# A change to a kernel

A Trainium2 kernel in Tile for eight cores. Each change is traced through the code before it is run; then its result is given, and at the end why.

## The inputs

From the reference program:

~~~python
kernel_name = 'mk_prb_d1_jaxref_r8_dfd5ea'
~~~

The reference program's inputs, by name, type and shape, before any split over the cores:

~~~text
L0_attn_hidden_states: bfloat16 [1, 2048, 128]
L0_attn_Wq: bfloat16 [128, 1024]
L0_attn_Wk: bfloat16 [128, 1024]
L0_attn_Wv: bfloat16 [128, 1024]
L0_attn_Wo: bfloat16 [1024, 128]
L0_attn_rel_emb: bfloat16 [32, 16]
L0_ffn_router_w: bfloat16 [128, 14]
L0_ffn_w1: bfloat16 [14, 128, 256]
L0_ffn_b1: bfloat16 [14, 256]
L0_ffn_w2: bfloat16 [14, 256, 128]
L0_ffn_b2: bfloat16 [14, 128]
~~~

## The kernel

This version passes the check below. Lines that stand in the diff are not repeated here, as marked.

~~~python
# ... lines 1 to 17 stand in the diff
def _bucket(rel):
    n = abs(rel)
    starts = [0, 1, 2, 3, 4, 5, 6, 7, 8, 12, 16, 23, 32, 46, 64, 91]
# ... lines 21 to 30 stand in the diff
    out_d = outs[0][0]
    Wq, Wk, Wv, Wo = (ins["L0_attn_W" + c] for c in "qkvo")
    rel = ins["L0_attn_rel_emb"]
# ... lines 34 to 39 stand in the diff
    from contextlib import ExitStack
    with ExitStack() as ctx:
        const = ctx.enter_context(tc.sbuf_pool(name="const", bufs=1))
# ... lines 43 to 151 stand in the diff
                kt = 2 * j + kk
                for h in range(2):
                    hp = slice(64 * h, 64 * h + 64)
                    nc.tensor.matmul(
                        s[:, h, kk * 256 : kk * 256 + 256],
                        lhsT=kT[hp, kt * 128 : kt * 128 + 128],
                        rhs=qT[hp, c * 256 : c * 256 + 256],
                        start=True, stop=True, skip_group_check=True,
# ... lines 160 to 166 stand in the diff
                    v = p[:, :, kk * 256 : kk * 256 + 256]
                    nc.vector.tensor_tensor(v, v, strip[:, :, 128 - 128 * kk : 384 - 128 * kk], ALU.mult)
            elif j == c - 1:
                v = p[:, :, 256:384]
                nc.vector.tensor_tensor(v, v, strip[:, :, 256:384], ALU.mult)
            elif j == c + 1:
# ... lines 173 to 179 stand in the diff
                    d = kt - (2 * c + qq)
                    vv = v1 if abs(d) <= 1 else (vL if d < 0 else vR)
# ... lines 182 to 196 stand in the diff
            nc.vector.tensor_tensor(oo[:], o[0][:], o1[:], ALU.add)
            z = oo[:, :, :, 64]
            rz = work.tile([128, 2, 2], F32, name="rz", tag="rz")
# ... lines 200 to 351 stand in the diff
~~~

## The check

Each version is built for the chip and then run in the instruction-level simulator with its race detector on. The run must end, and the outputs must be finite and agree with the reference within bounds. A version can fail by a data race, a semaphore race, a deadlock, NaN or inf, wrong values, a read of memory that it has not written, or a refusal by the build. The simulator fills memory that was never written with NaN and refuses most reads of bytes that still belong to an earlier tile. Tile gives a tile its slot at its first write; tiles of one tag take their slots in the order in which the code first writes them, while other ready work may be reordered; a deadlock over slots is found when the kernel is built.

## Change 1, to the kernel above

~~~diff
--- before.py
+++ after.py
@@ -1,17 +1,21 @@
 import numpy as np
+import ml_dtypes
 import concourse.bass as bass
 import concourse.tile as tile
 from concourse import mybir
 ACT = mybir.ActivationFunctionType
 ALU = mybir.AluOpType
 AX = mybir.AxisListType
+ET = mybir.EngineType
 F32 = mybir.dt.float32
 BF16 = mybir.dt.bfloat16
+I32 = mybir.dt.int32
 NT = 16
 NCH = 8
 NJ = 8
 NE = 14
 L = 512
+W = 258
 GROUPS = [list(range(8))]
 def input_shard_spec():
     return {}
@@ -21,10 +25,11 @@
     b = sum(1 for s in starts if n >= s) - 1
     return b + (16 if rel > 0 else 0)
 def _onehot():
-    oh = np.zeros((32, L), np.float32)
+    oh = np.zeros((32, L + 32), np.float32)
     for i in range(L):
         oh[_bucket(255 - i), i] = 1.0
-    return oh
+    oh[:, L:] = np.eye(32)
+    return oh.astype(ml_dtypes.bfloat16)
 def kernel(tc: tile.TileContext, ins: dict, outs: list) -> None:
     nc = tc.nc
     x_d = ins["L0_attn_hidden_states"][0]
@@ -34,6 +39,7 @@
     rw, w1, b1, w2, b2 = (ins["L0_ffn_" + n] for n in ("router_w", "w1", "b1", "w2", "b2"))
     oh_d = nc.inline_tensor(_onehot(), name="bucket_onehot")
     ident_d = nc.inline_tensor(np.eye(128, dtype=np.float32), name="ident_f32")
+    identb_d = nc.inline_tensor(np.eye(128).astype(ml_dtypes.bfloat16), name="ident_bf16")
     iota_d = nc.inline_tensor(np.tile(100.0 - np.arange(NE, dtype=np.float32), (128, 1)), name="iota_desc")
     skew_d = nc.dram_tensor("skew_scratch", [2, 128, L], BF16)
     oh_s = nc.dram_tensor("onehot_scratch", [NE, 256], BF16)
@@ -43,109 +49,130 @@
         work = ctx.enter_context(tc.sbuf_pool(name="work", bufs=3))
         ps_s = ctx.enter_context(tc.psum_pool(name="ps_s", bufs=2))
         ps_o = ctx.enter_context(tc.psum_pool(name="ps_o", bufs=1))
-        ps_m = ctx.enter_context(tc.psum_pool(name="ps_m", bufs=2))
-        pid_sp = nc.sync.partition_id()
-        pid_act = nc.scalar.partition_id()
+        ps_a = ctx.enter_context(tc.psum_pool(name="ps_a", bufs=1))
+        ps_b = ctx.enter_context(tc.psum_pool(name="ps_b", bufs=1))
+        ctx.enter_context(tc.manual_schedule(engines={ET.PE, ET.Activation, ET.SP}))
         x_sb = const.tile([128, NT, 128], BF16, name="x_sb")
         xv = x_d.rearrange("(t p) d -> p t d", p=128)
-        nc.sync.dma_start(out=x_sb[:, 0:4, :], in_=xv[:, 0:4, :])
         wq = const.tile([128, 128], BF16, name="wq")
         wk = const.tile([128, 128], BF16, name="wk")
         wv = const.tile([128, 128], BF16, name="wv")
         wo = const.tile([128, 128], BF16, name="wo")
-        rele = const.tile([32, 16], BF16, name="rele")
+        rel2 = const.tile([32, 2], BF16, name="rel2")
+        ident = const.tile([128, 128], BF16, name="ident")
         ident_f = const.tile([128, 128], F32, name="ident_f")
-        oh = const.tile([32, L], F32, name="oh")
+        oh = const.tile([32, L + 32], BF16, name="oh")
         iota = const.tile([128, NE], F32, name="iota")
         xo = const.tile([128, 2, 128], BF16, name="xo")
-        nc.gpsimd.dma_start(out=ident_f[:], in_=ident_d[:, :])
-        nc.gpsimd.dma_start(out=oh[:], in_=oh_d[:, :])
-        nc.scalar.dma_start(out=wk[:], in_=Wk[:, bass.ds(pid_act * 128, 128)])
-        nc.sync.dma_start(out=x_sb[:, 4:8, :], in_=xv[:, 4:8, :])
-        nc.scalar.dma_start(out=wq[:], in_=Wq[:, bass.ds(pid_act * 128, 128)])
-        nc.sync.dma_start(out=x_sb[:, 8:16, :], in_=xv[:, 8:16, :])
-        nc.scalar.dma_start(out=wv[:], in_=Wv[:, bass.ds(pid_act * 128, 128)])
-        rel2 = const.tile([32, 2], BF16, name="rel2")
-        nc.sync.dma_start(out=rel2[:], in_=rel[:, bass.ds(pid_sp * 2, 2)], allow_slow_non_contiguous=True)
-        nc.sync.dma_start(out=wo[:], in_=Wo[bass.ds(pid_sp * 128, 128), :])
-        nc.sync.dma_start(out=xo[:], in_=x_d[bass.ds(pid_sp * 256, 256), :].rearrange("(t p) d -> p t d", p=128))
         rw_sb = const.tile([128, NE], BF16, name="rw_sb")
         b1_sb = const.tile([NE, 256], BF16, name="b1_sb")
         b2_sb = const.tile([NE, 128], BF16, name="b2_sb")
         w1_sb = const.tile([128, NE, 256], BF16, name="w1_sb")
         w2_sb = const.tile([128, NE, 2, 128], BF16, name="w2_sb")
-        nc.sync.dma_start(out=rw_sb[:], in_=rw[:, :])
+        nc.sync.dma_start(out=x_sb[:, 0:2, :], in_=xv[:, 0:2, :])
+        nc.sync.dma_start(out=x_sb[:, 2:4, :], in_=xv[:, 2:4, :])
+        pid_act = nc.scalar.partition_id()
+        nc.scalar.dma_start(out=wk[:], in_=Wk[:, bass.ds(pid_act * 128, 128)])
+        nc.scalar.dma_start(out=wq[:], in_=Wq[:, bass.ds(pid_act * 128, 128)])
+        nc.gpsimd.dma_start(out=ident[:], in_=identb_d[:, :])
+        nc.gpsimd.dma_start(out=oh[:], in_=oh_d[:, :])
+        pid_sp = nc.sync.partition_id()
+        nc.sync.dma_start(out=rel2[:], in_=rel[:, bass.ds(pid_sp * 2, 2)], allow_slow_non_contiguous=True)
+        nc.sync.dma_start(out=x_sb[:, 4:8, :], in_=xv[:, 4:8, :])
+        nc.sync.dma_start(out=wv[:], in_=Wv[:, bass.ds(pid_sp * 128, 128)])
+        nc.sync.dma_start(out=x_sb[:, 8:12, :], in_=xv[:, 8:12, :])
+        nc.sync.dma_start(out=x_sb[:, 12:16, :], in_=xv[:, 12:16, :])
+        nc.gpsimd.dma_start(out=ident_f[:], in_=ident_d[:, :])
         nc.gpsimd.dma_start(out=iota[:], in_=iota_d[:, :])
-        nc.sync.dma_start(out=b1_sb[:], in_=b1[:, :])
-        nc.sync.dma_start(out=b2_sb[:], in_=b2[:, :])
-        nc.sync.dma_start(out=w1_sb[:], in_=w1.rearrange("e d f -> d e f"))
-        nc.sync.dma_start(out=w2_sb[:], in_=w2.rearrange("e (t p) d -> p e t d", p=128))
-        ident = const.tile([128, 128], BF16, name="ident")
-        nc.vector.tensor_copy(ident[:], ident_f[:])
-        oh_b = const.tile([32, L], BF16, name="oh_b")
-        nc.gpsimd.tensor_copy(oh_b[:], oh[:])
-        recv = [const.tile([128, 8, 260], BF16, name=f"recv{c}") for c in range(NCH)]
+        def late_loads():
+            nc.sync.dma_start(out=wo[:], in_=Wo[bass.ds(pid_sp * 128, 128), :])
+            nc.sync.dma_start(out=xo[:], in_=x_d[bass.ds(pid_sp * 256, 256), :].rearrange("(t p) d -> p t d", p=128))
+            nc.sync.dma_start(out=rw_sb[:], in_=rw[:, :])
+            nc.sync.dma_start(out=b1_sb[:], in_=b1[:, :])
+            nc.sync.dma_start(out=b2_sb[:], in_=b2[:, :])
+            nc.sync.dma_start(out=w1_sb[:], in_=w1.rearrange("e d f -> d e f"))
+            nc.sync.dma_start(out=w2_sb[:], in_=w2.rearrange("e (t p) d -> p e t d", p=128))
+        recv = [const.tile([128, 8, W], BF16, name=f"recv{c}") for c in range(NCH)]
         mrecv = const.tile([128, 8, 256], BF16, name="mrecv")
         cc = ctx.enter_context(
             tc.collective(replica_groups=GROUPS, shared_outs=[r[:] for r in recv] + [mrecv[:]], sems=NCH + 1)
         )
         def ln_stats(src, n, nm):
-            st = work.tile([128, n, 6], F32, name="st_" + nm, tag="st")
-            mv = work.tile([128, n, 2], F32, name="mv_" + nm, tag="mv")
+            st = const.tile([128, n, 6], F32, name="st_" + nm)
+            mv = const.tile([128, n, 2], F32, name="mv_" + nm)
             for t in range(n):
                 nc.vector.bn_stats(st[:, t, :], src[:, t, :])
+            for t in range(n):
                 nc.vector.bn_aggr(mv[:, t, :], st[:, t, :])
-            ve = work.tile([128, n], F32, name="ve_" + nm, tag="ve")
-            nc.vector.tensor_scalar(ve[:], mv[:, :, 1], 1e-5, None, ALU.add)
-            lnv = work.tile([128, n], F32, name="lnv_" + nm, tag="lnv")
-            nc.scalar.activation(lnv[:], ve[:], ACT.Ln)
-            rs = work.tile([128, n], F32, name="rs_" + nm, tag="rs")
-            nc.scalar.activation(rs[:], lnv[:], ACT.Exp, scale=-0.5)
-            return mv, rs
+            v = const.tile([128, n], F32, name="v_" + nm)
+            y = const.tile([128, n], F32, name="y_" + nm)
+            t1 = const.tile([128, n], F32, name="t_" + nm)
+            nc.vector.tensor_scalar(v[:], mv[:, :, 1], 1e-5, None, ALU.add)
+            nc.vector.tensor_scalar(y[:].bitcast(I32), v[:].bitcast(I32), -0.5, 1597463007.0, ALU.mult, ALU.add)
+            for _ in range(3):
+                nc.vector.scalar_tensor_tensor(t1[:], y[:], -0.5, y[:], ALU.mult, ALU.mult)
+                nc.vector.tensor_tensor(t1[:], t1[:], v[:], ALU.mult)
+                nc.vector.scalar_tensor_tensor(y[:], t1[:], 1.5, y[:], ALU.add, ALU.mult)
+            nb = const.tile([128, n], F32, name="nb_" + nm)
+            nc.vector.scalar_tensor_tensor(nb[:], mv[:, :, 0], -1.0, y[:], ALU.mult, ALU.mult)
+            return y, nb
         xnT = const.tile([128, NT, 128], BF16, name="xnT")
         qT = const.tile([128, 2048], BF16, name="qT")
         kT = const.tile([128, 2048], BF16, name="kT")
         v1 = const.tile([128, NT, 2, 65], BF16, name="v1")
         vL = const.tile([128, NT, 2, 65], BF16, name="vL")
         vR = const.tile([128, NT, 2, 65], BF16, name="vR")
-        nc.gpsimd.memset(v1[:], 1.0)
+        nc.gpsimd.memset(v1[:, :, :, 64:65], 1.0)
         strip = const.tile([128, 2, 384], BF16, name="strip")
         u_sb = const.tile([128, 2, L], BF16, name="u_sb")
         ends = const.tile([128, 2, 2], F32, name="ends")
-        def bias_setup():
-            nmax = work.tile([128, 2], F32, name="nmax")
+        nmax = const.tile([128, 2], F32, name="nmax")
+        def bias_mm(h):
+            ps = (ps_a if h == 0 else ps_b).tile([128, 512], F32, name="ps_u", tag="m")
+            nc.tensor.matmul(ps[:], lhsT=rel2[:, h : h + 1].to_broadcast([32, 128]), rhs=oh[:, 0:L], start=True, stop=True)
+            return ps
+        def bias_max():
+            pm = ps_o.tile([128, 2, 32], F32, name="pm", tag="o0")
             for h in range(2):
-                ps = ps_m.tile([128, 512], F32, name="ps_u", tag="m")
-                nc.tensor.matmul(ps[:], lhsT=rel2[:, h : h + 1].to_broadcast([32, 128]), rhs=oh_b[:], start=True, stop=True)
-                nc.vector.tensor_reduce(nmax[:, h : h + 1], ps[:], AX.X, ALU.max, negate=True)
-                nc.scalar.activation(u_sb[:, h, :], ps[:], ACT.Exp, bias=nmax[:, h : h + 1])
-                nc.vector.tensor_copy(ends[:, h, 0:1], u_sb[:, h, 510:511])
-                nc.vector.tensor_copy(ends[:, h, 1:2], u_sb[:, h, 0:1])
-                nc.sync.dma_start(out=skew_d[h, :, :], in_=u_sb[:, h, :])
-                flat = skew_d[h, :, :].flatten()
-                src = flat[127 : 127 + 128 * (L - 1)].rearrange("(p m) -> p m", p=128)[:, 0:384]
-                nc.sync.dma_start(out=strip[:, h, :], in_=src)
-        def group(g):
-            mv, rs = ln_stats(x_sb[:, 4 * g : 4 * g + 4, :], 4, f"g{g}")
-            pt = ps_m.tile([128, 4, 128], BF16, name="pt", tag="m")
-            for t in range(4):
-                xn = work.tile([128, 128], BF16, name="xn", tag="xn")
-                nc.vector.tensor_scalar(xn[:], x_sb[:, 4 * g + t, :], mv[:, t, 0:1], rs[:, t : t + 1], ALU.subtract, ALU.mult)
-                nc.tensor.transpose(pt[:, t, :], xn[:], ident[:])
-            nc.vector.tensor_copy(xnT[:, 4 * g : 4 * g + 4, :], pt[:])
-            rhs = xnT[:, 4 * g : 4 * g + 4, :]
-            for w, dst in ((wk, kT), (wq, qT)):
-                pp = ps_m.tile([128, 512], F32, name="pp", tag="m")
-                nc.tensor.matmul(pp[:], lhsT=w[:], rhs=rhs, start=True, stop=True)
-                nc.vector.tensor_copy(dst[:, g * 512 : (g + 1) * 512], pp[:])
-            pv = ps_m.tile([128, 4, 2, 64], F32, name="pv", tag="m")
-            for t in range(4):
-                nc.tensor.matmul(pv[:, t, :, :], lhsT=xnT[:, 4 * g + t, :], rhs=wv[:], start=True, stop=True, skip_group_check=True)
-            sl = slice(4 * g, 4 * g + 4)
+                nc.tensor.matmul(pm[:, h, :], lhsT=rel2[:, h : h + 1].to_broadcast([32, 128]), rhs=oh[:, L : L + 32], start=True, stop=True, skip_group_check=True)
+            nc.vector.tensor_reduce(nmax[:], pm[:], AX.X, ALU.max, negate=True)
+        def bias_exp(h, ps):
+            nc.scalar.activation(u_sb[:, h, :], ps[:], ACT.Exp, bias=nmax[:, h : h + 1])
+            nc.gpsimd.tensor_copy(ends[:, h, 0:1], u_sb[:, h, 510:511])
+            nc.gpsimd.tensor_copy(ends[:, h, 1:2], u_sb[:, h, 0:1])
+            nc.sync.dma_start(out=skew_d[h, :, :], in_=u_sb[:, h, :])
+        def bias_strip(h):
+            flat = skew_d[h, :, :].flatten()
+            src = flat[127 : 127 + 128 * (L - 1)].rearrange("(p m) -> p m", p=128)[:, 0:384]
+            nc.sync.dma_start(out=strip[:, h, :], in_=src)
+        def g_norm(t0, n, nm, eng):
+            y, nb = ln_stats(x_sb[:, t0 : t0 + n, :], n, nm)
+            xn = const.tile([128, n, 128], BF16, name="xn_" + nm)
+            for t in range(n):
+                e = eng[t % len(eng)]
+                e.tensor_scalar(xn[:, t, :], x_sb[:, t0 + t, :], y[:, t : t + 1], nb[:, t : t + 1], ALU.mult, ALU.add)
+            return xn
+        def g_trans(t0, n, xn, pool):
+            pt = pool.tile([128, n, 128], BF16, name="pt", tag="m")
+            for t in range(n):
+                nc.tensor.transpose(pt[:, t, :], xn[:, t, :], ident[:])
+            nc.vector.tensor_copy(xnT[:, t0 : t0 + n, :], pt[:])
+        def g_proj(t0, n, w, dst, pool, on_act=False):
+            pp = pool.tile([128, n * 128], F32, name="pp", tag="m")
+            nc.tensor.matmul(pp[:], lhsT=w[:], rhs=xnT[:, t0 : t0 + n, :], start=True, stop=True)
+            if on_act:
+                nc.scalar.copy(dst[:, t0 * 128 : (t0 + n) * 128], pp[:])
+            else:
+                nc.vector.tensor_copy(dst[:, t0 * 128 : (t0 + n) * 128], pp[:])
+        def g_v(t0, n, pool):
+            pv = pool.tile([128, n, 2, 64], F32, name="pv", tag="m")
+            for t in range(n):
+                nc.tensor.matmul(pv[:, t, :, :], lhsT=xnT[:, t0 + t, :], rhs=wv[:], start=True, stop=True, skip_group_check=True)
+            sl = slice(t0, t0 + n)
             nc.vector.tensor_copy(v1[:, sl, :, 0:64], pv[:])
             for h in range(2):
-                nc.gpsimd.tensor_scalar(vL[:, sl, h, :], v1[:, sl, h, :], ends[:, h, 0:1], None, ALU.mult)
-                nc.gpsimd.tensor_scalar(vR[:, sl, h, :], v1[:, sl, h, :], ends[:, h, 1:2], None, ALU.mult)
+                nc.gpsimd.tensor_scalar(vL[:, sl, h, :], v1[:, sl, h, :], ends[:, h, 0:1], 1.0, ALU.mult, ALU.mult)
+                nc.gpsimd.tensor_scalar(vR[:, sl, h, :], v1[:, sl, h, :], ends[:, h, 1:2], 1.0, ALU.mult, ALU.mult)
         def qk(c, j):
             s = ps_s.tile([128, 2, 512], F32, name="s", tag="s")
             for kk in range(2):
@@ -160,7 +187,7 @@
                     )
             return s
         def softexp(c, j, s):
-            p = work.tile([128, 2, 512], BF16, name="p", tag="p", bufs=4)
+            p = work.tile([128, 2, 512], BF16, name="p", tag="p", bufs=14)
             nc.scalar.activation(p[:], s[:], ACT.Exp)
             if j == c:
                 for kk in range(2):
@@ -173,7 +200,7 @@
                 v = p[:, :, 128:256]
                 nc.vector.tensor_tensor(v, v, strip[:, :, 0:128], ALU.mult)
             return p
-        def av(c, j, p, o):
+        def av(c, j, p, o, first, last):
             for kk in range(2):
                 kt = 2 * j + kk
                 for qq in range(2):
@@ -182,15 +209,16 @@
                     for h in range(2):
                         for half in range(2):
                             rp = slice(64 * half, 64 * half + 64)
-                            first = kt == 0 and qq == 0 and h == 0
-                            last = kt == NT - 1
                             nc.tensor.matmul(
                                 o[half][:, qq, h, :],
                                 lhsT=p[rp, h, kk * 256 + qq * 128 : kk * 256 + qq * 128 + 128],
                                 rhs=vv[rp, kt, h, :],
-                                start=first, stop=last, skip_group_check=True,
+                                start=first and kk == 0 and qq == 0 and h == 0,
+                                stop=last and kk == 1,
+                                skip_group_check=True,
                             )
-        def finish(c, o):
+        fin = {}
+        def finish1(c, o):
             o1 = work.tile([128, 2, 2, 65], F32, name="o1", tag="o1")
             nc.vector.tensor_copy(o1[:], o[1][:])
             oo = work.tile([128, 2, 2, 65], F32, name="oo", tag="oo")
@@ -200,152 +228,261 @@
             nc.vector.reciprocal(rz[:], z)
             on = work.tile([128, 2, 2, 64], BF16, name="on", tag="on")
             nc.vector.tensor_tensor(on[:], oo[:, :, :, 0:64], rz[:].unsqueeze(3).to_broadcast([128, 2, 2, 64]), ALU.mult)
-            pt = ps_m.tile([128, 2, 128], BF16, name="pto", tag="m")
+            fin[c] = on
+        def finish2(c):
+            on = fin[c]
+            pt = ps_a.tile([128, 2, 128], BF16, name="pto", tag="m")
             for qq in range(2):
                 nc.tensor.transpose(pt[:, qq, :], on[:, qq, :, :].rearrange("p h d -> p (h d)"), ident[:])
             oT = work.tile([128, 2, 128], BF16, name="oT", tag="oT")
             nc.vector.tensor_copy(oT[:], pt[:])
-            po = ps_m.tile([128, 2, 128], F32, name="po", tag="m")
+            fin[c] = oT
+        def finish3(c):
+            oT = fin[c]
+            po = ps_a.tile([128, 2, 128], F32, name="po", tag="m")
             for qq in range(2):
                 nc.tensor.matmul(po[:, qq, :], lhsT=oT[:, qq, :], rhs=wo[:], start=True, stop=True, skip_group_check=True)
-            snd = work.tile([128, 2, 130], BF16, name="snd", tag="snd")
-            nc.gpsimd.memset(snd[:, :, 128:130], 0.0)
+            snd = work.tile([128, 2, 129], BF16, name="snd", tag="snd")
+            nc.gpsimd.memset(snd[:, :, 128:129], 0.0)
             nc.vector.tensor_copy(snd[:, :, 0:128], po[:])
             inc = cc.remote_dma_broadcast_einops(
                 recv[c][:], snd[:].rearrange("p a b -> p (a b)"), remote_sem=cc.sems[c], repeat="R p f -> S p R f"
             )
             cc.wait_inc(cc.sems[c], inc, acquire=[recv[c][:]])
-        def combine(c):
+        sums = {}
+        def combine(c, eng):
             r = recv[c]
-            a = work.tile([128, 4, 260], BF16, name="ca", tag="ca")
-            nc.vector.tensor_tensor(a[:], r[:, 0:4, :], r[:, 4:8, :], ALU.add)
-            b = work.tile([128, 2, 260], BF16, name="cb", tag="cb")
-            nc.vector.tensor_tensor(b[:], a[:, 0:2, :], a[:, 2:4, :], ALU.add)
-            d = work.tile([128, 260], BF16, name="cd", tag="cd")
-            nc.vector.tensor_tensor(d[:], b[:, 0, :], b[:, 1, :], ALU.add)
-            base = work.tile([128, 256], BF16, name="cbase", tag="cbase")
-            nc.vector.tensor_tensor(
-                base[:].rearrange("p (a b) -> p a b", a=2), x_sb[:, 2 * c : 2 * c + 2, :],
-                mrecv[:, c, :].rearrange("p (a b) -> p a b", a=2), ALU.add)
+            a = work.tile([128, 4, W], BF16, name="ca", tag="ca")
+            eng.tensor_tensor(a[:], r[:, 0:4, :], r[:, 4:8, :], ALU.add)
+            b = work.tile([128, 2, W], BF16, name="cb", tag="cb")
+            eng.tensor_tensor(b[:], a[:, 0:2, :], a[:, 2:4, :], ALU.add)
+            d = work.tile([128, 2, 129], BF16, name="cd", tag=f"cd{c}", bufs=1)
+            eng.tensor_tensor(d[:].rearrange("p a b -> p (a b)"), b[:, 0, :], b[:, 1, :], ALU.add)
+            sums[c] = d
+        base = const.tile([128, NT, 128], BF16, name="base")
+        def mk_base():
+            nc.gpsimd.tensor_tensor(base[:], x_sb[:], mrecv[:].rearrange("p c (a b) -> p (c a) b", a=2), ALU.add)
+        def emit_out(c, eng):
             f = work.tile([128, 2, 128], BF16, name="cf", tag="cf")
-            nc.vector.tensor_tensor(f[:], base[:].rearrange("p (a b) -> p a b", a=2), d[:].rearrange("p (a b) -> p a b", a=2)[:, :, 0:128], ALU.add)
+            eng.tensor_tensor(f[:], base[:, 2 * c : 2 * c + 2, :], sums[c][:, :, 0:128], ALU.add)
             nc.sync.dma_start(out=out_d[c * 256 : c * 256 + 256, :].rearrange("(t p) d -> p t d", p=128), in_=f[:])
         moe = {}
-        def moe_route():
-            mv, rs = ln_stats(xo, 2, "own")
-            xnf = work.tile([128, 2, 128], F32, name="xnf")
-            for t in range(2):
-                nc.vector.tensor_scalar(xnf[:, t, :], xo[:, t, :], mv[:, t, 0:1], rs[:, t : t + 1], ALU.subtract, ALU.mult)
-            pt = ps_m.tile([128, 2, 128], F32, name="pt_own", tag="m")
-            for t in range(2):
-                nc.tensor.transpose(pt[:, t, :], xnf[:, t, :], ident_f[:])
-            xTf = work.tile([128, 2, 128], F32, name="xTf")
+        def moe_ln():
+            y, nb = ln_stats(xo, 2, "own")
+            xnf = const.tile([128, 2, 128], F32, name="xnf")
+            for t in range(2):
+                nc.vector.tensor_scalar(xnf[:, t, :], xo[:, t, :], y[:, t : t + 1], nb[:, t : t + 1], ALU.mult, ALU.add)
+            rwf = const.tile([128, NE], F32, name="rwf")
+            nc.gpsimd.tensor_copy(rwf[:], rw_sb[:])
+            moe.update(xnf=xnf, rwf=rwf)
+        def moe_tr():
+            pt = ps_b.tile([128, 2, 128], F32, name="pt_own", tag="m")
+            for t in range(2):
+                nc.tensor.transpose(pt[:, t, :], moe["xnf"][:, t, :], ident_f[:])
+            xTf = const.tile([128, 2, 128], F32, name="xTf")
             nc.vector.tensor_copy(xTf[:], pt[:])
             xTb = const.tile([128, 256], BF16, name="xTb")
             nc.gpsimd.tensor_copy(xTb[:], xTf[:].rearrange("p a b -> p (a b)"))
-            rwf = work.tile([128, NE], F32, name="rwf")
-            nc.gpsimd.tensor_copy(rwf[:], rw_sb[:])
-            pl = ps_m.tile([128, 2, NE], F32, name="pl", tag="m")
-            for t in range(2):
-                nc.tensor.matmul(pl[:, t, :], lhsT=xTf[:, t, :], rhs=rwf[:], start=True, stop=True, skip_group_check=True)
-            lg = work.tile([128, 2, NE], F32, name="lg")
+            moe.update(xTf=xTf, xTb=xTb)
+        def moe_logits():
+            pl = ps_b.tile([128, 2, NE], F32, name="pl", tag="m")
+            for t in range(2):
+                nc.tensor.matmul(pl[:, t, :], lhsT=moe["xTf"][:, t, :], rhs=moe["rwf"][:], start=True, stop=True, skip_group_check=True)
+            lg = const.tile([128, 2, NE], F32, name="lg")
             nc.vector.tensor_copy(lg[:], pl[:])
-            nm = work.tile([128, 2], F32, name="nm")
+            nm = const.tile([128, 2], F32, name="nm")
             nc.vector.tensor_reduce(nm[:], lg[:], AX.X, ALU.max, negate=True)
-            sm = work.tile([128, 2], F32, name="sm")
-            ex = work.tile([128, 2, NE], F32, name="ex")
-            tt = work.tile([128, 2, NE], F32, name="tt")
+            ex = const.tile([128, 2, NE], F32, name="ex")
+            tt = const.tile([128, 2, NE], F32, name="tt")
             for t in range(2):
                 nc.vector.tensor_scalar(lg[:, t, :], lg[:, t, :], nm[:, t : t + 1], None, ALU.add)
                 nc.vector.scalar_tensor_tensor(tt[:, t, :], lg[:, t, :], 0.0, iota[:], ALU.is_ge, ALU.mult)
-            nc.scalar.activation(ex[:], lg[:], ACT.Exp)
-            nc.vector.tensor_reduce(sm[:], ex[:], AX.X, ALU.add)
+            m2 = const.tile([128, 2], F32, name="m2")
+            nc.vector.tensor_reduce(m2[:], tt[:], AX.X, ALU.max)
+            ohm = const.tile([128, 2, NE], BF16, name="ohm")
+            for t in range(2):
+                nc.vector.tensor_scalar(ohm[:, t, :], tt[:, t, :], m2[:, t : t + 1], None, ALU.is_equal)
+            moe.update(lg=lg, ex=ex, ohm=ohm)
+        def moe_weight():
+            nc.scalar.activation(moe["ex"][:], moe["lg"][:], ACT.Exp)
+            sm = const.tile([128, 2], F32, name="sm")
+            nc.vector.tensor_reduce(sm[:], moe["ex"][:], AX.X, ALU.add)
             wt = const.tile([128, 2], F32, name="wt")
             nc.vector.reciprocal(wt[:], sm[:])
-            m2 = work.tile([128, 2], F32, name="m2")
-            nc.vector.tensor_reduce(m2[:], tt[:], AX.X, ALU.max)
-            ohm = work.tile([128, 2, NE], BF16, name="ohm")
-            for t in range(2):
-                nc.vector.tensor_scalar(ohm[:, t, :], tt[:, t, :], m2[:, t : t + 1], None, ALU.is_equal)
-            ptm = ps_m.tile([NE, 2, 128], BF16, name="ptm", tag="m")
-            for t in range(2):
-                nc.tensor.transpose(ptm[:, t, :], ohm[:, t, :], ident[:])
+            moe["wt"] = wt
+        def moe_mask():
+            ptm = ps_b.tile([NE, 2, 128], BF16, name="ptm", tag="m")
+            for t in range(2):
+                nc.tensor.transpose(ptm[:, t, :], moe["ohm"][:, t, :], ident[:])
             ohT = const.tile([NE, 256], BF16, name="ohT")
             nc.vector.tensor_copy(ohT[:], ptm[:].rearrange("e a b -> e (a b)"))
             nc.sync.dma_start(out=oh_s[:, :], in_=ohT[:])
             msk = const.tile([128, NE, 256], BF16, name="msk")
             nc.sync.dma_start(out=msk[:], in_=oh_s[:, :].unsqueeze(0).to_broadcast([128, NE, 256]))
-            moe.update(xTb=xTb, wt=wt, ohT=ohT, msk=msk)
-        def moe_mask_x(lo, hi):
-            if "xm" not in moe:
-                moe["xm"] = const.tile([128, NE, 256], BF16, name="xm")
-            nc.gpsimd.tensor_tensor(
-                moe["xm"][:, lo:hi, :], moe["msk"][:, lo:hi, :],
+            moe.update(ohT=ohT, msk=msk)
+        xm = const.tile([128, NE, 256], BF16, name="xm")
+        hm = const.tile([128, 2, NE, 256], BF16, name="hm")
+        hid = const.tile([128, 2, 256], BF16, name="hid")
+        def moe_mask_x(lo, hi, eng):
+            eng.tensor_tensor(
+                xm[:, lo:hi, :], moe["msk"][:, lo:hi, :],
                 moe["xTb"][:].unsqueeze(1).to_broadcast([128, hi - lo, 256]), ALU.mult)
-        def moe_w1():
-            hid = const.tile([128, 2, 256], BF16, name="hid")
-            ph = ps_m.tile([128, 2, 256], F32, name="ph", tag="m")
+        def moe_mask_h(ft, lo, hi, eng):
+            eng.tensor_tensor(
+                hm[:, ft, lo:hi, :], moe["msk"][:, lo:hi, :],
+                hid[:, ft, :].unsqueeze(1).to_broadcast([128, hi - lo, 256]), ALU.mult)
+        def w1_jobs():
+            jobs = []
+            def alloc():
+                moe["ph"] = ps_b.tile([128, 2, 256], F32, name="ph", tag="m")
+            def bias(ft):
+                nc.tensor.matmul(moe["ph"][:, ft, :], lhsT=b1_sb[:, 128 * ft : 128 * ft + 128], rhs=moe["ohT"][:], start=ft == 0, stop=False, skip_group_check=True)
+            def mm(ft, e):
+                nc.tensor.matmul(moe["ph"][:, ft, :], lhsT=w1_sb[:, e, 128 * ft : 128 * ft + 128], rhs=xm[:, e, :], start=False, stop=e == NE - 1, skip_group_check=True)
+            jobs.append(lambda: (alloc(), bias(0), bias(1)))
+            for e in range(NE):
+                jobs.append(lambda e=e: (mm(0, e), mm(1, e)))
+            return jobs
+        def moe_gelu():
+            nc.scalar.activation(hid[:], moe["ph"][:], ACT.Gelu)
+        def w2_jobs():
+            jobs = []
+            def alloc():
+                moe["pmo"] = ps_b.tile([128, 2, 128], F32, name="pmo", tag="m")
+            def bias(t):
+                nc.tensor.matmul(moe["pmo"][:, t, :], lhsT=moe["ohT"][:, 128 * t : 128 * t + 128], rhs=b2_sb[:], start=t == 0, stop=False, skip_group_check=True)
+            def mm(t, ft, e):
+                nc.tensor.matmul(moe["pmo"][:, t, :], lhsT=hm[:, ft, e, 128 * t : 128 * t + 128], rhs=w2_sb[:, e, ft, :], start=False, stop=(ft == 1 and e == NE - 1), skip_group_check=True)
+            jobs.append(lambda: (alloc(), bias(0), bias(1)))
             for ft in range(2):
-                fs = slice(128 * ft, 128 * ft + 128)
-                nc.tensor.matmul(ph[:, ft, :], lhsT=b1_sb[:, fs], rhs=moe["ohT"][:], start=True, stop=False, skip_group_check=True)
                 for e in range(NE):
-                    nc.tensor.matmul(ph[:, ft, :], lhsT=w1_sb[:, e, fs], rhs=moe["xm"][:, e, :], start=False, stop=e == NE - 1, skip_group_check=True)
-            nc.scalar.activation(hid[:], ph[:], ACT.Gelu)
-            moe["hid"] = hid
-        def moe_mask_h(ft, lo, hi):
-            if "hm" not in moe:
-                moe["hm"] = const.tile([128, 2, NE, 256], BF16, name="hm")
-            nc.gpsimd.tensor_tensor(
-                moe["hm"][:, ft, lo:hi, :], moe["msk"][:, lo:hi, :],
-                moe["hid"][:, ft, :].unsqueeze(1).to_broadcast([128, hi - lo, 256]), ALU.mult)
-        def moe_w2():
-            po = ps_m.tile([128, 2, 128], F32, name="pmo", tag="m")
-            for t in range(2):
-                ts_ = slice(128 * t, 128 * t + 128)
-                nc.tensor.matmul(po[:, t, :], lhsT=moe["ohT"][:, ts_], rhs=b2_sb[:], start=True, stop=False, skip_group_check=True)
-                for ft in range(2):
-                    for e in range(NE):
-                        nc.tensor.matmul(po[:, t, :], lhsT=moe["hm"][:, ft, e, ts_], rhs=w2_sb[:, e, ft, :], start=False, stop=(ft == 1 and e == NE - 1), skip_group_check=True)
-            mo = work.tile([128, 2, 128], BF16, name="mo")
-            for t in range(2):
-                nc.vector.tensor_scalar(mo[:, t, :], po[:, t, :], moe["wt"][:, t : t + 1], None, ALU.mult)
+                    jobs.append(lambda e=e, ft=ft: (mm(0, ft, e), mm(1, ft, e)))
+            return jobs
+        def moe_send():
+            mo = const.tile([128, 2, 128], BF16, name="mo")
+            for t in range(2):
+                nc.vector.tensor_scalar(mo[:, t, :], moe["pmo"][:, t, :], moe["wt"][:, t : t + 1], None, ALU.mult)
             inc = cc.remote_dma_broadcast_einops(
                 mrecv[:], mo[:].rearrange("p a b -> p (a b)"), remote_sem=cc.sems[NCH], repeat="R p f -> S p R f")
             cc.wait_inc(cc.sems[NCH], inc, acquire=[mrecv[:]])
-        bias_setup()
-        steps = [(c, j) for c in range(NCH) for j in range(NJ)]
-        prev = None
+        steps = []
+        for jp in range(4):
+            for c in range(2):
+                steps += [(c, 2 * jp), (c, 2 * jp + 1)]
+        for c in range(2, NCH):
+            order = [j for j in (c, c - 1, c + 1) if j < NJ]
+            order += [j for j in range(NJ) if j not in order]
+            steps += [(c, j) for j in order]
+        avq = []
+        for c in range(NCH):
+            avq += [(c, j) for (cc_, j) in steps if cc_ == c]
+        step_of = {s: i for i, s in enumerate(steps)}
+        bias_max()
+        psu = [bias_mm(0), bias_mm(1)]
+        xn0 = g_norm(0, 2, "g0", [nc.vector])
+        bias_exp(0, psu[0])
+        bias_exp(1, psu[1])
+        g_trans(0, 2, xn0, ps_a)
+        xn1 = g_norm(2, 2, "g1", [nc.vector, nc.gpsimd])
+        g_proj(0, 2, wk, kT, ps_b)
+        g_proj(0, 2, wq, qT, ps_a, on_act=True)
+        events = {}
+        def at(i, f):
+            events.setdefault(i, []).append(f)
+        xns = {}
+        def norm_group(g):
+            xns[g] = g_norm(4 * g, 4, f"G{g}", [nc.gpsimd])
+        def pe_group_a(g):
+            g_trans(4 * g, 4, xns[g], ps_a)
+        def pe_group_b(g):
+            g_proj(4 * g, 4, wk, kT, ps_b)
+        def head2():
+            g_trans(2, 2, xn1, ps_a)
+            g_proj(2, 2, wk, kT, ps_b)
+            g_proj(2, 2, wq, qT, ps_a)
+            bias_strip(0)
+            bias_strip(1)
+            norm_group(1)
+            g_v(0, 4, ps_b)
+            late_loads()
+        at(0, head2)
+        at(2, lambda: (pe_group_a(1), pe_group_b(1), norm_group(2)))
+        at(4, lambda: g_v(4, 4, ps_a))
+        at(6, lambda: (pe_group_a(2), pe_group_b(2), norm_group(3)))
+        at(8, lambda: g_v(8, 4, ps_a))
+        at(10, lambda: (pe_group_a(3), pe_group_b(3)))
+        at(11, lambda: (g_v(12, 4, ps_a), moe_ln()))
+        at(12, lambda: g_proj(4, 4, wq, qT, ps_b))
+        at(13, lambda: (g_proj(8, 4, wq, qT, ps_a)))
+        at(14, lambda: (g_proj(12, 4, wq, qT, ps_b)))
+        at(15, moe_tr)
+        at(17, moe_logits)
+        at(19, moe_weight)
+        at(20, moe_mask)
+        for k in range(7):
+            at(22 + k, lambda k=k: moe_mask_x(2 * k, 2 * k + 2, nc.vector))
+        w1j = w1_jobs()
+        for k, f in enumerate(w1j):
+            at(25 + (k * 2) // 3, f)
+        tg = 25 + (len(w1j) * 2) // 3 + 1
+        at(tg, moe_gelu)
+        for k in range(14):
+            ft, e0 = k // 7, 2 * (k % 7)
+            at(tg + 1 + k // 2, lambda ft=ft, e0=e0: moe_mask_h(ft, e0, e0 + 2, nc.vector))
+        w2j = w2_jobs()
+        for k, f in enumerate(w2j):
+            at(tg + 3 + k // 3, f)
+        tm = tg + 3 + len(w2j) // 3 + 1
+        at(tm, moe_send)
+        at(tm + 6, mk_base)
+        for c in range(6):
+            at(min(62, max(tm + 7 + c, 8 * c + 20)), lambda c=c: emit_out(c, nc.gpsimd))
         o = None
-        for i, (c, j) in enumerate(steps):
-            if c == 0 and j % 2 == 0:
-                group(j // 2)
-            s = qk(c, j)
-            p = softexp(c, j, s)
-            if prev is not None:
-                pc, pj, pp = prev
-                if pj == 0:
+        ptr = 0
+        slot = 0
+        ps = {}
+        LAG = 2
+        nsteps = len(steps)
+        done_c = {}
+        while ptr < len(avq):
+            i = slot
+            if i < nsteps:
+                c, j = steps[i]
+                s = qk(c, j)
+                ps[(c, j)] = softexp(c, j, s)
+            for f in events.pop(i, []):
+                f()
+            njobs = 0
+            while ptr < len(avq) and njobs < (2 if i < nsteps else 1):
+                c, j = avq[ptr]
+                si = step_of[(c, j)]
+                lag = LAG if i < nsteps - 1 else 1
+                if si > i - lag:
+                    break
+                first = ptr % NJ == 0
+                last = ptr % NJ == NJ - 1
+                if first:
+                    if njobs > 0:
+                        break
                     o = [ps_o.tile([128, 2, 2, 65], F32, name=f"o{h}", tag=f"o{h}") for h in range(2)]
-                av(pc, pj, pp, o)
-                if pj == NJ - 1:
-                    finish(pc, o)
-            if (c, j) == (1, 2):
-                moe_route()
-            if (c, j) == (1, 5):
-                moe_mask_x(0, 7)
-                moe_mask_x(7, NE)
-            if (c, j) == (3, 0):
-                moe_w1()
-                for ft in range(2):
-                    moe_mask_h(ft, 0, 7)
-                    moe_mask_h(ft, 7, NE)
-            if (c, j) == (5, 4):
-                moe_w2()
-            if j == 6 and c >= 2 and c >= 7:
-                for cx in range(6):
-                    combine(cx)
-            prev = (c, j, p)
-        pc, pj, pp = prev
-        av(pc, pj, pp, o)
-        finish(pc, o)
-        combine(6)
-        combine(7)
+                av(c, j, ps[(c, j)], o, first, last)
+                ptr += 1
+                njobs += 1
+                if last:
+                    finish1(c, o)
+                    if c < NCH - 1:
+                        at(i + 2, lambda c=c: finish2(c))
+                        at(i + 3, lambda c=c: finish3(c))
+                        if c < 6:
+                            at(i + 8, lambda c=c: combine(c, nc.gpsimd))
+                    break
+            slot += 1
+        for i in sorted(events):
+            for f in events[i]:
+                f()
+        finish2(7)
+        finish3(7)
+        combine(6, nc.vector)
+        emit_out(6, nc.vector)
+        combine(7, nc.vector)
+        emit_out(7, nc.vector)
~~~

### Trace

1. The diff, hunk by hunk.
 - Header and `_onehot`: adds `ET`, `I32`, `W = 258`; `oh` becomes bf16 `[32, L + 32]` with an identity in its last 32 columns.
 - Constants: adds `ident_bf16`.
 - Pools: `ps_m` (2 bufs) becomes `ps_a` and `ps_b` (1 each); `manual_schedule` covers PE, Activation and SP.
 - Loads: reordered, some moved to `late_loads`; `recv` width falls from 260 to 258.
 - `ln_stats`: Ln/Exp replaced by a bit-trick rsqrt on int32 views.
 - Bias: `bias_setup` split into `bias_mm`, `bias_max` (tag `o0`), `bias_exp`, `bias_strip`.
 - `group` split into `g_norm`, `g_trans`, `g_proj`, `g_v`.
 - `p` goes to 14 bufs; `av` takes `first` and `last`.
 - `finish`, `combine` and the MoE are split into event pieces.
 - The driver becomes a slot loop with `events` and an AV queue.

2. PSUM space. `s` is `[128, 2, 512]` fp32, two banks, two bufs: 4. `o0` and `o1`: 1040 bytes each, 2 banks. `ps_a` and `ps_b`: 2. The total is 8 of 8, and `pm` reuses `o0`. It fits.

3. SBUF. The constants come to about 132,000 bytes a partition (`recv` 8 x 4128 = 33,024, `hm` 14,336, `w1`, `w2`, `xm`, `msk` 7,168 each). `p` takes 14 x 2048 = 28,672 and the rest of `work` about 26,000. Roughly 187,000 bytes stands well under 208 KiB.

4. Is the rsqrt right? The seed is `-0.5 * bits + 1597463007`. The Trainium skill's vector engine page says integer operands are converted to fp32, so the seed is rounded by about a hundred units in the bits, a small relative error. Each round forms `-0.5*y*y`, times `v`, then `(t1 + 1.5) * y`: Newton's step, three times. `nb = -mean*y`, so `x*y + nb` is the normalised value. The values are good.

5. Does the new maximum change the softmax? `pm` holds all 32 bucket values. Bucket 16 is never used, since `rel > 0` gives at least 17, but the shift multiplies `strip`, `ends` and hence numerator and denominator alike. It cancels.

6. Does `p` with 14 bufs stall? If slots went in strict rotation, tile 16 would need tile 2, step `(1,0)`, whose `av` is issued in slot 16 after `softexp`. ACT would wait for PE, but PE's path to that `av` runs through `qk` of step 16, needing `s` of step 14, and nothing on it waits for the exponential of step 16. No cycle forms. Slots 16 to 19 then drain steps 2,3,6,7,10,11,14,15.

7. PE order over the one-buf pools. `ph` is held in `ps_b` from slot 25 to the gelu at `tg` = 25 + 10 + 1 = 36; `pmo` from 39 to `moe_send` at `tm` = 39 + 9 + 1 = 49. No other `ps_b` tile is first written in those spans, and `finish2`/`finish3` use `ps_a`. The last `ps_a` projection is at slot 13, before `finish2(0)` at 17. No crossing.

8. Projections before `qk`. Step 0 needs `kT` and `qT` columns 0:256, written by the two `g_proj(0, 2, ...)` before the loop. Step 1 needs `kT` 256:512, written in `head2` at slot 0. Step 4 needs group 1, slot 2. Step 12 needs group 3, slot 10. Step 16 needs `qT` 512:768, slot 12. Each writer precedes its reader.

9. `strip`, the operand of `softexp`. Its only writer is `nc.sync.dma_start(out=strip[:, h, :], in_=src)` in `bias_strip(h)`. Before the loop come `bias_max()`, `bias_mm`, `g_norm`, `bias_exp(0, ...)`, `bias_exp(1, ...)`, `g_trans`, `g_norm` and two `g_proj`. `bias_exp` now stops at the DMA into `skew_d`; it does not fill `strip`. The two `bias_strip` calls stand only in `head2`, registered by `at(0, head2)`.

10. Does slot 0 run `head2` before the first reader? The loop reads `ps[(c, j)] = softexp(c, j, s)` and only afterwards `for f in events.pop(i, []): f()`. `steps[0]` is `(0, 0)`, since `jp = 0`, `c = 0` gives `(0, 0)` first. There `j == c`, so `softexp` takes the first branch and issues, for `kk` 0 and 1, `nc.vector.tensor_tensor(v, v, strip[:, :, 128 - 128 * kk : 384 - 128 * kk], ALU.mult)`, over columns 128:384 and 0:256. No earlier instruction has written any byte of `strip`.

11. Could scheduling rescue that read? Dependencies follow the order in which the code issues accesses. The later DMA is a write after this read, so it would be held behind the multiply rather than placed before it. The tile has not even had its first write, at which it would get a slot. The old code called `bias_setup()` ahead of every step; that order has gone. Step 1, `(0,1)`, comes after `head2` and reads properly, so exactly the first step is hit, on every schedule and every core.

12. Remaining places. `v1` for `(0,0)` is read at slot 2, written at slot 0. `xm` pair `e//2` is written at slot `22 + e//2`, used at `25 + 2(e+1)//3`: for `e = 13`, 28 against 34. `hm` for `ft = 1, e = 12` is at 43, used at 48. `combine(5)` runs at 57, `emit_out(5)` at 61. `snd` is 2 x 129 = 258 columns, matching `W`. These hold.

13. Weighing: the read of `strip` in step `(0,0)` before either `bias_strip` is certain and early. It should show first as a read of memory never written. NaN through `p`, or a refusal by the build over a tile with no write, are other faces of the same fault and less likely labels.

Verdict before the run: it reads memory that it has not written, or goes out of bounds (chance of passing: 4 in 100).

### Result

The version read memory that it had not written, or went out of bounds.

~~~text
concourse.bass_interp.WorkerFailure: Worker process crashed during simulation: 1 (exit code 1), 2 (exit code 1), 3 (exit code 1), 4 (exit code 1), 5 (exit code 1), 6 (exit code 1), 7 (exit code 1), 8 (exit code 1)
Worker 1 raised RuntimeError: Attempt to read data for sbuf tensor strip_166 (id: 37) accessed memory that's uninitialized
(The other workers' errors are in this exception's `raised`, and on stderr.)
~~~

## Trying a fix

Steps 9 to 11 found this fault. The message's `strip_166` is the tile `strip`, and worker 1 stopped where step 10 puts the first read, in `softexp` of `(0, 0)`. A repair needs both `bias_strip` calls between `bias_exp(1, psu[1])` and the slot loop, since `u_sb` is complete there.

~~~diff
--- before.py
+++ after.py
@@ -383,4 +383,6 @@
         bias_exp(0, psu[0])
         bias_exp(1, psu[1])
+        bias_strip(0)
+        bias_strip(1)
         g_trans(0, 2, xn0, ps_a)
         xn1 = g_norm(2, 2, "g1", [nc.vector, nc.gpsimd])
@@ -401,6 +403,4 @@
             g_proj(2, 2, wk, kT, ps_b)
             g_proj(2, 2, wq, qT, ps_a)
-            bias_strip(0)
-            bias_strip(1)
             norm_group(1)
             g_v(0, 4, ps_b)
~~~

Both strip loads now precede every multiply by `strip`, and each follows its own write of `skew_d`. On SP they wait only for the two exponentials, which need `rel2`, `oh` and `nmax`; those loads are already issued, so no cycle forms. No tile or buffer is added. The remaining risk is a fault that the early stop hid, in the collective or the routed values; a recount of the slots shows none. Chance of passing: 85 in 100.

The patched version passed the check.

The run confirms that filling `strip` before the loop cures the fault; the patched version was not run on a chip. The patch gives up no part of the change, and SP's issue order is the same. The cause's "needs both `bias_strip` calls between" is too narrow: `bias_strip(0)` could follow `bias_exp(0, psu[0])` directly, or slot 0's events could run before `softexp`. The forecast's "wait only for the two exponentials" omits the `skew_d` writes, which the strip loads also await.

## Why change 1 failed

The deciding rule comes from the code's order and the run: a read issued before the tile's first write has no producer to wait for, and a write issued later is ordered behind that read. Before the change, `bias_setup()` stood ahead of all steps and protected these multiplies.

On a chip (not run) the same order would multiply the diagonal weights of query chunk 0 by leftover SBUF bytes. The harm is real there.

The trace in hindsight. Steps 9 to 11 decided the case and hold. The first result settles the weighing in step 13 between a build refusal, NaN and an uninitialized read: the program was built, all eight workers crashed in simulation, and the one error printed is the uninitialized read. The recounts of 8 PSUM banks, `tg` = 36, `tm` = 49, the AV drain in slots 16 to 19 and slots 57 and 61 for chunk 5 agree with the code. The patched version keeps the places closed in steps 6 to 8 and 12, and its passing run showed no second fault behind the first.

To carry over. When setup is moved into events keyed to a loop slot, check whether that slot's body runs before its events, and whether the first trip already reads what the event writes.
